# A change to a kernel

A Trainium2 kernel in raw Bass. Each change is traced through the code before it is run; then its result is given, and at the end why.

## The reference

~~~python
import numpy as np
import jax
import jax.numpy as jnp
def _softmax(x, axis=-1):
    return jax.nn.softmax(x, axis=axis)
def _gelu(x):
    return jax.nn.gelu(x, approximate=True)
def _silu(x):
    return jax.nn.silu(x)
def _sigmoid(x):
    return jax.nn.sigmoid(x)
def _layernorm(x, axis=-1, eps=1e-05):
    m = jnp.mean(x, axis=axis, keepdims=True)
    v = jnp.var(x, axis=axis, keepdims=True)
    return (x - m) / jnp.sqrt(v + eps)
def _scatter_add(tgt, idx, src, axis=0):
    return tgt.at[idx].add(src)
def _segment_sum(src, seg, n):
    return jax.ops.segment_sum(src, seg, n)
kernel_name = 'mk_adj_resnorm_d1_adj_r2_261cc5'
def setup_inputs(seed: int=0):
    np.random.seed(seed)
    _w = jnp.asarray
    def _rec_inputs():
        import jax
        import jax.numpy as jnp
        _gk = jax.random.key(seed)
        x = -8.776e-05 + 1 * jax.random.normal(jax.random.fold_in(_gk, 1), (4096, 256), jnp.float32)
        _a = jax.random.bernoulli(jax.random.fold_in(_gk, 2), 0.000976562, (4096, 4096))
        _a = jnp.logical_or(_a, jnp.eye(4096, dtype=bool))
        _af = _a.astype(jnp.float32)
        _af = _af * jax.random.uniform(jax.random.fold_in(_gk, 3), (4096, 4096), jnp.float32, 0.05, 1)
        adj = _af
        return (x, adj)
    x, adj = _rec_inputs()
    def _L0_gnn_setup():
        import jax, jax.numpy as jnp
        import numpy as np
        N = 5000
        IN_F = 256
        OUT_F = 256
        key = jax.random.key(seed)
        k1, k2, k3 = jax.random.split(key, 3)
        x = jax.random.normal(k1, (N, IN_F), dtype=jnp.float32)
        adj = jax.random.uniform(k2, (N, N), dtype=jnp.float32)
        stdv = 1.0 / np.sqrt(OUT_F)
        weight = jax.random.uniform(k3, (IN_F, OUT_F), dtype=jnp.float32, minval=-stdv, maxval=stdv)
        t = jnp.ones((1,), dtype=jnp.float32)
        return {'x': x, 'adj': adj, 't': t, 'weight': weight}
    _L0_gnn_all = _L0_gnn_setup()
    _L0_gnn_in = {k: v for k, v in _L0_gnn_all.items() if k in ('t', 'weight')}
    del _L0_gnn_all
    return {'x': x, 'adj': adj, 'L0_gnn_t': _L0_gnn_in['t'], 'L0_gnn_weight': _L0_gnn_in['weight']}
def reference(x, adj, L0_gnn_t, L0_gnn_weight):
    import jax
    import jax.numpy as jnp
    def _L0_gnn_ref(x, adj, t, weight):
        import jax, jax.numpy as jnp
        import numpy as np
        N = 5000
        IN_F = 256
        OUT_F = 256
        ts = t[0]
        support = x @ weight
        return (1.0 - ts) * support + ts * (adj @ support)
    x = _layernorm(x + _L0_gnn_ref(x, adj, L0_gnn_t, L0_gnn_weight), axis=-1)
    return x
_drawn_inputs = setup_inputs
def setup_inputs(seed=0):
    import zlib
    import numpy as np
    out = dict(_drawn_inputs(seed))
    spreads = {}
    factors = {}
    for name, (base, spread) in spreads.items():
        noise = np.random.default_rng([zlib.crc32(name.encode()), seed]).standard_normal(out[name].shape)
        drawn = base * np.exp(spread * noise) if base else spread * noise
        out[name] = jnp.asarray(drawn.astype(out[name].dtype))
    for name, factor in factors.items():
        out[name] = (out[name] * factor).astype(out[name].dtype)
    return out
~~~

## The kernel

This version passes the check below. Lines that stand in the diff are not repeated here, as marked.

~~~python
from contextlib import ExitStack
import concourse.bass as bass
# ... lines 3 to 27 stand in the diff
            return ctx.enter_context(nc.sbuf_tensor(name, shape, dt))
        def sem(name):
            return ctx.enter_context(nc.semaphore(name))
        def sems(name, n):
            return [sem(f"{name}{i}") for i in range(n)]
# ... lines 33 to 327 stand in the diff
            for name, a in arrays.items()]
    out = nc.dram_tensor("out", (nodes, feats), mybir.dt.float32, kind="ExternalOutput").ap()
    gnn_layernorm_kernel(nc, *args, out)
    return run_bass_kernel_spmd(nc, [arrays], core_ids=[0]).results[0]["out"]
~~~

## The check

Each version is built for the chip and then run in the instruction-level simulator with its race detector on. The run must end, and the outputs must be finite and agree with the reference within bounds. A version can fail by a data race, a semaphore race, a deadlock, NaN or inf, wrong values, a read of memory that it has not written, or a refusal by the build. The simulator fills memory that was never written with NaN and refuses most reads of bytes that still belong to an earlier tile.

## Change 1, to the kernel above

~~~diff
--- before.py
+++ after.py
@@ -3,25 +3,22 @@
 import numpy as np
 from concourse import mybir
 P = 128
-CHUNK_BLOCKS = 16
+WIDE = 512
+GROUP = 4
 RING = 4
-X_TILES = 2
-X_RING = 4
+X_RING = 3
+WARM = 9
 EPS = 1e-5
-def at_start(n):
-    return isinstance(n, int) and n == 0
-def gnn_layernorm_kernel(nc, xT, x, adjT, t, W, out):
+def gnn_layernorm_kernel(nc, x_sta, xT, adjT, t, W, out):
     f32, f32r = mybir.dt.float32, mybir.dt.float32r
     ALU, ACT = mybir.AluOpType, mybir.ActivationFunctionType
-    nodes, feats = x.shape
-    TILES = nodes // P
+    nodes, feats = out.shape
+    BLOCKS = nodes // P
     KT = feats // P
-    CHUNK = CHUNK_BLOCKS * P
-    PER_TILE = TILES // CHUNK_BLOCKS
-    PAIRS = TILES // 2
-    X_CHUNKS = TILES // X_TILES
-    S_ROUNDS = X_CHUNKS // X_RING
-    assert PER_TILE == 2 and RING == 2 * PER_TILE and S_ROUNDS <= RING
+    CHUNKS = nodes // WIDE
+    GROUPS = BLOCKS // GROUP
+    TILES = WIDE // P
+    assert GROUPS == 2 * RING and KT == 2 and TILES == GROUP
     ctx = ExitStack()
     with ctx:
         def sb(name, shape, dt=f32):
@@ -33,295 +30,329 @@
         w_raw = sb("w_raw", [P, KT, feats])
         w_hi = sb("w_hi", [P, KT, feats], f32r)
         w_lo = sb("w_lo", [P, KT, feats], f32r)
-        x_raw = sb("x_raw", [P, X_RING, KT, X_TILES * P])
-        x_hi = sb("x_hi", [P, X_RING, KT, X_TILES * P], f32r)
-        x_lo = sb("x_lo", [P, X_RING, KT, X_TILES * P], f32r)
-        S = sb("S", [P, TILES, 2 * feats], f32r)
-        a_raw = sb("a_raw", [P, RING, CHUNK])
-        a_hi = sb("a_hi", [P, RING, CHUNK], f32r)
-        a_lo = sb("a_lo", [P, RING, CHUNK], f32r)
+        x_raw = sb("x_raw", [P, X_RING, GROUP, feats])
+        x_hi = sb("x_hi", [P, BLOCKS, feats], f32r)
+        x_lo = sb("x_lo", [P, BLOCKS, feats], f32r)
+        a_raw = sb("a_raw", [P, RING, GROUP, WIDE])
+        a_hi = sb("a_hi", [P, RING, GROUP, WIDE], f32r)
+        a_lo = sb("a_lo", [P, RING, GROUP, WIDE], f32r)
+        xt = sb("xt", [P, 2, KT, WIDE])
+        rows = sb("rows", [P, 2, TILES, feats])
+        z = sb("z", [P, KT, WIDE])
+        z_hi = sb("z_hi", [P, KT, WIDE], f32r)
+        z_lo = sb("z_lo", [P, KT, WIDE], f32r)
         t_col = sb("t_col", [P, 1])
         omt_col = sb("omt_col", [P, 1])
-        x_rows = sb("x_rows", [P, 2, feats])
-        base = sb("base", [P, 2, feats])
-        s_sum = sb("s_sum", [P, 2, feats])
-        s_scaled = sb("s_scaled", [P, 2, feats])
-        y_part = sb("y_part", [P, feats])
-        y = sb("y", [P, feats])
-        stats = sb("stats", [P, 6])
-        mean_var = sb("mean_var", [P, 2])
-        var_eps = sb("var_eps", [P, 1])
-        std = sb("std", [P, 1])
-        rstd0 = sb("rstd0", [P, 1])
-        newton_q = sb("newton_q", [P, 1])
-        newton_c = sb("newton_c", [P, 1])
-        rstd = sb("rstd", [P, 1])
-        normed = sb("normed", [P, 2, feats])
-        s_ps = [ctx.enter_context(nc.psum_tensor(f"s_ps{i}", [P, X_TILES, feats], f32)) for i in range(X_RING)]
-        agg = [ctx.enter_context(nc.psum_tensor(f"agg{i}", [P, 2 * feats], f32)) for i in range(2)]
-        w_loaded, t_loaded = sem("w_loaded"), sem("t_loaded")
-        w_hi_ready, w_lo_ready = sem("w_hi_ready"), sem("w_lo_ready")
-        omt_ready = sem("omt_ready")
+        stats = sb("stats", [P, TILES, 6])
+        mean_var = sb("mean_var", [P, TILES, 2])
+        var_eps = sb("var_eps", [P, TILES])
+        std = sb("std", [P, TILES])
+        rstd0 = sb("rstd0", [P, TILES])
+        newton_s = sb("newton_s", [P, TILES])
+        newton_q = sb("newton_q", [P, TILES])
+        newton_c = sb("newton_c", [P, TILES])
+        rstd = sb("rstd", [P, TILES])
+        def y_tile(i):
+            return x_raw[:, 0, i]
+        def normed(c):
+            return x_raw[:, 1 + c % 2]
+        agg = [[ctx.enter_context(nc.psum_tensor(f"agg{i}{k}", [P, WIDE], f32)) for k in range(KT)]
+               for i in range(2)]
+        out_ps = [ctx.enter_context(nc.psum_tensor(f"out_ps{i}", [P, WIDE], f32)) for i in range(TILES)]
+        zeros_ready = sem("zeros_ready")
+        w_loaded, w_hi_ready, w_lo_ready = sem("w_loaded"), sem("w_hi_ready"), sem("w_lo_ready")
+        t_loaded, omt_ready = sem("t_loaded"), sem("omt_ready")
         x_loaded = sems("x_loaded", X_RING)
-        x_hi_ready, x_lo_ready = sems("x_hi_ready", X_RING), sems("x_lo_ready", X_RING)
-        s_acc_ready = sems("s_acc_ready", X_RING)
-        s_hi_ready = sems("s_hi_ready", X_RING)
-        s_lo_ready = sems("s_lo_ready", X_RING)
+        x_hi_ready, x_lo_ready = sem("x_hi_ready"), sem("x_lo_ready")
+        a0_loaded = sems("a0_loaded", GROUP - 1)
+        a0_hi_ready, a0_lo_ready = sem("a0_hi_ready"), sem("a0_lo_ready")
         a_loaded = sems("a_loaded", RING)
         a_hi_ready, a_lo_ready = sems("a_hi_ready", RING), sems("a_lo_ready", RING)
         a_used = sems("a_used", RING)
-        rows_loaded = sem("rows_loaded")
-        s_sum_ready, s_scaled_ready, base_ready = sem("s_sum_ready"), sem("s_scaled_ready"), sem("base_ready")
-        y_part_ready = sem("y_part_ready")
-        y_ready = sems("y_ready", 2)
+        agg0_ready = sem("agg0_ready")
+        xt_loaded, rows_loaded = sems("xt_loaded", 2), sems("rows_loaded", 2)
+        xt_scaled = sem("xt_scaled")
+        z_ready, z_hi_ready, z_lo_ready = sems("z_ready", KT), sems("z_hi_ready", KT), sems("z_lo_ready", KT)
+        prod_ready = sems("prod_ready", TILES)
+        y_ready = sems("y_ready", TILES)
         stats_ready, mean_var_ready = sem("stats_ready"), sem("mean_var_ready")
         var_eps_ready, std_ready, rstd0_ready = sem("var_eps_ready"), sem("std_ready"), sem("rstd0_ready")
-        newton_q_ready, newton_c_ready = sem("newton_q_ready"), sem("newton_c_ready")
+        newton_s_ready, newton_q_ready, newton_c_ready = sem("newton_s_ready"), sem("newton_q_ready"), sem("newton_c_ready")
         rstd_ready, normed_ready = sem("rstd_ready"), sem("normed_ready")
         stored = sems("stored", 2)
         block = ctx.enter_context(nc.Block())
+        def turn(c, g):
+            return 2 * c + g // RING
         @block.sync
         def _(sp):
-            def load_x(chunk, slot):
-                sp.dma_start(x_raw[:, slot], xT[bass.ds(chunk, 1)].rearrange("c p k n -> p (c k) n")
-                             ).then_inc(x_loaded[slot], 16)
-            def load_adj(chunk, slot):
-                sp.dma_start(a_raw[:, slot], adjT[bass.ds(chunk, 1)].rearrange("c p n -> p (c n)")
-                             ).then_inc(a_loaded[slot], 16)
-            def load_rows(pair):
-                sp.dma_start(x_rows[:, :, :], x[bass.ds(pair * (2 * P), 2 * P)].rearrange("(u p) f -> p u f", p=P)
-                             ).then_inc(rows_loaded, 16)
-            def store(pair, u):
-                sp.wait_ge(normed_ready, pair * 2 + (u + 1))
-                sp.dma_start(out[bass.ds(pair * (2 * P) + u * P, P)], normed[:, u]).then_inc(stored[u], 16)
-            for slot in range(X_RING):
-                load_x(slot, slot)
+            def load_x(g):
+                if g >= X_RING:
+                    sp.wait_ge(x_lo_ready, g - X_RING + 1)
+                sp.dma_start(x_raw[:, g % X_RING], x_sta[:, g * GROUP:(g + 1) * GROUP]
+                             ).then_inc(x_loaded[g % X_RING], 16)
+            def load_adj(c, g):
+                slot = g % RING
+                if turn(c, g):
+                    sp.wait_ge(a_lo_ready[slot], turn(c, g))
+                sp.dma_start(a_raw[:, slot], adjT[c * GROUPS + g]).then_inc(a_loaded[slot], 16)
+            def load_xt(c):
+                if c >= 2:
+                    for k in range(KT):
+                        sp.wait_ge(z_ready[k], c - 1)
+                sp.dma_start(xt[:, c % 2], xT[c]).then_inc(xt_loaded[c % 2], 16)
+            def load_rows(c):
+                if c >= 2:
+                    for i in range(TILES):
+                        sp.wait_ge(y_ready[i], c - 1)
+                sp.dma_start(rows[:, c % 2], x_sta[:, c * TILES:(c + 1) * TILES]).then_inc(rows_loaded[c % 2], 16)
+            def store(c):
+                sp.wait_ge(normed_ready, (c + 1) * TILES)
+                sp.dma_start(out[c * WIDE:(c + 1) * WIDE].rearrange("(i p) f -> p i f", p=P), normed(c)
+                             ).then_inc(stored[c % 2], 16)
+            load_x(0)
+            for b in range(GROUP):
+                landed = a0_loaded[b] if b < GROUP - 1 else a_loaded[0]
+                sp.dma_start(a_raw[:, 0, b], adjT[0, :, b]).then_inc(landed, 16)
             sp.dma_start(t_col[:, :], t.partition_broadcast(P)).then_inc(t_loaded, 16)
-            for r in range(1, S_ROUNDS):
-                for slot in range(X_RING):
-                    sp.wait_ge(x_lo_ready[slot], r)
-                    load_x(r * X_RING + slot, slot)
-                load_adj(r - 1, r - 1)
-            for slot in range(S_ROUNDS - 1, RING):
-                load_adj(slot, slot)
+            for g in range(1, GROUPS):
+                load_x(g)
+                load_adj(0, g)
+            load_adj(1, 0)
+            load_xt(0)
             load_rows(0)
-            def refill(pair):
-                for slot in range(RING):
-                    sp.wait_ge(a_lo_ready[slot], pair + 1)
-                    load_adj(pair * RING + (RING + slot), slot)
-                sp.wait_ge(base_ready, pair + 1)
-                load_rows(pair + 1)
-            refill(0)
-            with sp.Fori(1, PAIRS - 1) as pair:
-                refill(pair)
-                store(pair - 1, 0)
-                store(pair - 1, 1)
-            for pair in (PAIRS - 2, PAIRS - 1):
-                store(pair, 0)
-                store(pair, 1)
-            for u in range(2):
-                sp.wait_ge(stored[u], 16 * PAIRS)
+            for c in range(1, CHUNKS):
+                for g in range(1, GROUPS):
+                    load_adj(c, g)
+                    if g == 2:
+                        load_xt(c)
+                    if g == 5:
+                        load_rows(c)
+                if c + 1 < CHUNKS:
+                    load_adj(c + 1, 0)
+                store(c - 1)
+            for i in range(TILES):
+                c = CHUNKS - 1
+                sp.wait_ge(normed_ready, c * TILES + i + 1)
+                sp.dma_start(out[c * WIDE + i * P:c * WIDE + (i + 1) * P], normed(c)[:, i]
+                             ).then_inc(stored[c % 2], 16)
+            sp.wait_ge(stored[0], 16 * (CHUNKS // 2))
+            sp.wait_ge(stored[1], 16 * (CHUNKS // 2 - 1 + TILES))
         @block.scalar
         def _(act):
-            def x_high(rnd, slot):
-                act.wait_ge(x_loaded[slot], 16 * (rnd + 1))
-                nc.scalar.activation(x_hi[:, slot], x_raw[:, slot], ACT.Copy).then_inc(x_hi_ready[slot], 1)
-            def s_high(rnd, slot):
-                act.wait_ge(s_acc_ready[slot], rnd + 1)
-                tile = (rnd * X_RING + slot) * X_TILES
-                nc.scalar.activation(S[:, bass.ds(tile, X_TILES), 0:feats], s_ps[slot][:, :, :], ACT.Copy
-                                     ).then_inc(s_hi_ready[slot], 1)
-            def a_high(rnd, slot):
-                act.wait_ge(a_loaded[slot], 16 * (rnd + 1))
-                if not at_start(rnd):
-                    act.wait_ge(a_used[slot], rnd)
+            def x_high(g):
+                act.wait_ge(x_loaded[g % X_RING], 16 * (g // X_RING + 1))
+                nc.scalar.activation(x_hi[:, g * GROUP:(g + 1) * GROUP], x_raw[:, g % X_RING], ACT.Copy
+                                     ).then_inc(x_hi_ready, 1)
+            def a_high(c, g):
+                slot = g % RING
+                act.wait_ge(a_loaded[slot], 16 * (turn(c, g) + 1))
+                if turn(c, g):
+                    act.wait_ge(a_used[slot], turn(c, g))
                 nc.scalar.activation(a_hi[:, slot], a_raw[:, slot], ACT.Copy).then_inc(a_hi_ready[slot], 1)
-            def root(tile):
-                act.wait_ge(var_eps_ready, tile + 1)
+            def z_high(c):
+                for k in range(KT):
+                    act.wait_ge(z_ready[k], c + 1)
+                    if c:
+                        act.wait_ge(prod_ready[TILES - 1], c)
+                    nc.scalar.activation(z_hi[:, k], z[:, k], ACT.Copy).then_inc(z_hi_ready[k], 1)
+            def root(c):
+                act.wait_ge(var_eps_ready, c + 1)
                 nc.scalar.activation(std[:, :], var_eps[:, :], ACT.Sqrt).then_inc(std_ready, 1)
             act.dma_start(w_raw[:, :, :], W.rearrange("(k p) n -> p k n", p=P)).then_inc(w_loaded, 16)
-            x_high(0, 0)
-            act.wait_ge(w_loaded, 16)
-            nc.scalar.activation(w_hi[:, :, :], w_raw[:, :, :], ACT.Copy).then_inc(w_hi_ready, 1)
-            for slot in range(1, X_RING):
-                x_high(0, slot)
-            with act.Fori(0, S_ROUNDS - 1) as rnd:
-                for slot in range(X_RING):
-                    s_high(rnd, slot)
-                    x_high(rnd + 1, slot)
-            a_high(0, 0)
-            for slot in range(X_RING):
-                s_high(S_ROUNDS - 1, slot)
-            for slot in range(1, RING):
-                a_high(0, slot)
-            with act.Fori(0, PAIRS - 1) as pair:
-                for u in range(2):
-                    a_high(pair + 1, 2 * u)
-                    a_high(pair + 1, 2 * u + 1)
-                    root(pair * 2 + u)
-            root(TILES - 2)
-            root(TILES - 1)
+            act.preload_act_table_set("sqrt_and_others")
+            x_high(0)
+            for b in range(GROUP):
+                act.wait_ge(a0_loaded[b] if b < GROUP - 1 else a_loaded[0], 16)
+                nc.scalar.activation(a_hi[:, 0, b], a_raw[:, 0, b], ACT.Copy
+                                     ).then_inc(a0_hi_ready if b < GROUP - 1 else a_hi_ready[0], 1)
+            for g in range(1, GROUPS):
+                x_high(g)
+                a_high(0, g)
+                if g == 1:
+                    act.wait_ge(w_loaded, 16)
+                    nc.scalar.activation(w_hi[:, :, :], w_raw[:, :, :], ACT.Copy).then_inc(w_hi_ready, 1)
+            for c in range(1, CHUNKS):
+                for g in range(GROUPS):
+                    if g == RING - 1:
+                        z_high(c - 1)
+                    a_high(c, g)
+                    if g == RING:
+                        root(c - 1)
+            z_high(CHUNKS - 1)
+            root(CHUNKS - 1)
         @block.gpsimd
         def _(pool):
-            with pool.Fori(0, S_ROUNDS) as rnd:
-                for slot in range(X_RING):
-                    pool.wait_ge(x_hi_ready[slot], rnd + 1)
-                    nc.gpsimd.tensor_tensor(x_lo[:, slot], x_raw[:, slot], x_hi[:, slot].bitcast(f32), ALU.subtract
-                                            ).then_inc(x_lo_ready[slot], 1)
-            def make_base(pair):
-                s_pair = S[:, bass.ds(pair * 2, 2), :].bitcast(f32)
-                nc.gpsimd.tensor_tensor(s_sum[:, :, :], s_pair[:, :, 0:feats], s_pair[:, :, feats:2 * feats],
-                                        ALU.add).then_inc(s_sum_ready, 1)
-                pool.wait_ge(s_sum_ready, pair + 1)
-                nc.gpsimd.tensor_tensor(s_scaled[:, :, :], s_sum[:, :, :],
-                                        omt_col[:, :].unsqueeze(2).broadcast_to([P, 2, feats]), ALU.mult
-                                        ).then_inc(s_scaled_ready, 1)
-                pool.wait_ge(s_scaled_ready, pair + 1)
-                pool.wait_ge(rows_loaded, 16 * (pair + 1))
-                if not at_start(pair):
-                    for u in range(2):
-                        pool.wait_ge(y_ready[u], pair)
-                nc.gpsimd.tensor_tensor(base[:, :, :], s_scaled[:, :, :], x_rows[:, :, :], ALU.add
-                                        ).then_inc(base_ready, 1)
+            def x_low(g):
+                pool.wait_ge(x_hi_ready, g + 1)
+                nc.gpsimd.tensor_tensor(x_lo[:, g * GROUP:(g + 1) * GROUP], x_raw[:, g % X_RING],
+                                        x_hi[:, g * GROUP:(g + 1) * GROUP].bitcast(f32), ALU.subtract
+                                        ).then_inc(x_lo_ready, 1)
+            def scale_xt(c):
+                pool.wait_ge(xt_loaded[c % 2], 16 * (c // 2 + 1))
+                nc.gpsimd.tensor_tensor(xt[:, c % 2], xt[:, c % 2],
+                                        omt_col[:, :].unsqueeze(2).broadcast_to([P, KT, WIDE]), ALU.mult
+                                        ).then_inc(xt_scaled, 1)
+            nc.gpsimd.memset(a_hi[:, RING - 1, 0].bitcast(f32), 0.0).then_inc(zeros_ready, 1)
+            for g in range(GROUPS):
+                x_low(g)
             pool.wait_ge(omt_ready, 1)
-            for slot in range(X_RING):
-                pool.wait_ge(s_lo_ready[slot], S_ROUNDS)
-            make_base(0)
-            with pool.Fori(1, PAIRS) as pair:
-                make_base(pair)
+            for c in range(CHUNKS):
+                scale_xt(c)
         @block.vector
         def _(dve):
-            def s_low(rnd, slot):
-                dve.wait_ge(s_hi_ready[slot], rnd + 1)
-                tile = (rnd * X_RING + slot) * X_TILES
-                nc.vector.tensor_tensor(S[:, bass.ds(tile, X_TILES), feats:2 * feats], s_ps[slot][:, :, :],
-                                        S[:, bass.ds(tile, X_TILES), 0:feats].bitcast(f32), ALU.subtract
-                                        ).then_inc(s_lo_ready[slot], 1)
-            def a_low(rnd, slot):
-                dve.wait_ge(a_hi_ready[slot], rnd + 1)
+            def a_low(c, g):
+                slot = g % RING
+                dve.wait_ge(a_hi_ready[slot], turn(c, g) + 1)
                 nc.vector.tensor_tensor(a_lo[:, slot], a_raw[:, slot], a_hi[:, slot].bitcast(f32), ALU.subtract
                                         ).then_inc(a_lo_ready[slot], 1)
-            def layernorm(pair, u):
-                tile = pair * 2 + u
-                dve.wait_ge(a_used[2 * u + 1], pair + 1)
-                dve.wait_ge(base_ready, pair + 1)
-                nc.vector.scalar_tensor_tensor(y_part[:, :], agg[u][:, 0:feats], t_col[:, :], base[:, u],
-                                               ALU.mult, ALU.add).then_inc(y_part_ready, 1)
-                dve.wait_ge(y_part_ready, tile + 1)
-                nc.vector.scalar_tensor_tensor(y[:, :], agg[u][:, feats:2 * feats], t_col[:, :], y_part[:, :],
-                                               ALU.mult, ALU.add).then_inc(y_ready[u], 1)
-                dve.wait_ge(y_ready[u], pair + 1)
-                nc.vector.bn_stats(stats[:, :], y[:, :]).then_inc(stats_ready, 1)
-                dve.wait_ge(t_loaded, 16)
-                dve.wait_ge(stats_ready, tile + 1)
-                nc.vector.bn_aggr(mean_var[:, :], stats[:, :]).then_inc(mean_var_ready, 1)
-                dve.wait_ge(mean_var_ready, tile + 1)
-                nc.vector.tensor_scalar(var_eps[:, :], mean_var[:, 1:2], EPS, None, ALU.add).then_inc(var_eps_ready, 1)
-                dve.wait_ge(std_ready, tile + 1)
+            def make_z(c):
+                dve.wait_ge(xt_scaled, c + 1)
+                for k in range(KT):
+                    if k == 0:
+                        dve.wait_ge(agg0_ready, c + 1)
+                    else:
+                        dve.wait_ge(a_used[RING - 1], turn(c, GROUPS - 1) + 1)
+                    if c:
+                        dve.wait_ge(z_hi_ready[k], c)
+                        dve.wait_ge(z_lo_ready[k], c)
+                    nc.vector.scalar_tensor_tensor(z[:, k], agg[c % 2][k][:, :], t_col[:, :], xt[:, c % 2, k],
+                                                   ALU.mult, ALU.add).then_inc(z_ready[k], 1)
+                for k in range(KT):
+                    dve.wait_ge(z_hi_ready[k], c + 1)
+                    if c:
+                        dve.wait_ge(prod_ready[TILES - 1], c)
+                    nc.vector.tensor_tensor(z_lo[:, k], z[:, k], z_hi[:, k].bitcast(f32), ALU.subtract
+                                            ).then_inc(z_lo_ready[k], 1)
+            def layernorm(c):
+                dve.wait_ge(rows_loaded[c % 2], 16 * (c // 2 + 1))
+                for i in range(TILES):
+                    dve.wait_ge(prod_ready[i], c + 1)
+                    if c:
+                        dve.wait_ge(normed_ready, c * TILES)
+                    nc.vector.tensor_tensor(y_tile(i), out_ps[i][:, 0:feats], rows[:, c % 2, i], ALU.add
+                                            ).then_inc(y_ready[i], 1)
+                    dve.wait_ge(y_ready[i], c + 1)
+                    nc.vector.bn_stats(stats[:, i], y_tile(i)).then_inc(stats_ready, 1)
+                for i in range(TILES):
+                    dve.wait_ge(stats_ready, c * TILES + i + 1)
+                    nc.vector.bn_aggr(mean_var[:, i], stats[:, i]).then_inc(mean_var_ready, 1)
+                dve.wait_ge(mean_var_ready, (c + 1) * TILES)
+                nc.vector.tensor_scalar(var_eps[:, :], mean_var[:, :, 1], EPS, None, ALU.add).then_inc(var_eps_ready, 1)
+                dve.wait_ge(std_ready, c + 1)
                 nc.vector.reciprocal(rstd0[:, :], std[:, :]).then_inc(rstd0_ready, 1)
-                dve.wait_ge(rstd0_ready, tile + 1)
-                nc.vector.tensor_scalar(newton_q[:, :], rstd0[:, :], rstd0[:, :], var_eps[:, :], ALU.mult, ALU.mult
+                dve.wait_ge(rstd0_ready, c + 1)
+                nc.vector.tensor_tensor(newton_s[:, :], rstd0[:, :], rstd0[:, :], ALU.mult).then_inc(newton_s_ready, 1)
+                dve.wait_ge(newton_s_ready, c + 1)
+                nc.vector.tensor_tensor(newton_q[:, :], newton_s[:, :], var_eps[:, :], ALU.mult
                                         ).then_inc(newton_q_ready, 1)
-                dve.wait_ge(newton_q_ready, tile + 1)
+                dve.wait_ge(newton_q_ready, c + 1)
                 nc.vector.tensor_scalar(newton_c[:, :], newton_q[:, :], -0.5, 1.5, ALU.mult, ALU.add
                                         ).then_inc(newton_c_ready, 1)
-                dve.wait_ge(newton_c_ready, tile + 1)
+                dve.wait_ge(newton_c_ready, c + 1)
                 nc.vector.tensor_tensor(rstd[:, :], newton_c[:, :], rstd0[:, :], ALU.mult).then_inc(rstd_ready, 1)
-                dve.wait_ge(rstd_ready, tile + 1)
-                if not at_start(pair):
-                    dve.wait_ge(stored[u], 16 * pair)
-                nc.vector.tensor_scalar(normed[:, u], y[:, :], mean_var[:, 0:1], rstd[:, :],
-                                        ALU.subtract, ALU.mult).then_inc(normed_ready, 1)
-            dve.wait_ge(w_hi_ready, 1)
-            nc.vector.tensor_tensor(w_lo[:, :, :], w_raw[:, :, :], w_hi[:, :, :].bitcast(f32), ALU.subtract
-                                    ).then_inc(w_lo_ready, 1)
-            dve.wait_ge(t_loaded, 16)
-            nc.vector.tensor_scalar(omt_col[:, :], t_col[:, :], -1.0, 1.0, ALU.mult, ALU.add).then_inc(omt_ready, 1)
-            with dve.Fori(0, S_ROUNDS - 1) as rnd:
-                for slot in range(X_RING):
-                    s_low(rnd, slot)
-            a_low(0, 0)
-            for slot in range(X_RING):
-                s_low(S_ROUNDS - 1, slot)
-            for slot in range(1, RING):
-                a_low(0, slot)
-            def pair_of_tiles(pair):
-                for u in range(2):
-                    a_low(pair + 1, 2 * u)
-                    a_low(pair + 1, 2 * u + 1)
-                    layernorm(pair, u)
-            pair_of_tiles(0)
-            with dve.Fori(1, PAIRS - 1) as pair:
-                pair_of_tiles(pair)
-            layernorm(PAIRS - 1, 0)
-            layernorm(PAIRS - 1, 1)
+                dve.wait_ge(rstd_ready, c + 1)
+                if c >= 2:
+                    dve.wait_ge(stored[c % 2], 16 * (c // 2))
+                for i in range(TILES):
+                    nc.vector.tensor_scalar(normed(c)[:, i], y_tile(i), mean_var[:, i, 0:1], rstd[:, i:i + 1],
+                                            ALU.subtract, ALU.mult).then_inc(normed_ready, 1)
+            for b in range(GROUP):
+                if b < GROUP - 1:
+                    dve.wait_ge(a0_hi_ready, b + 1)
+                else:
+                    dve.wait_ge(a_hi_ready[0], 1)
+                nc.vector.tensor_tensor(a_lo[:, 0, b], a_raw[:, 0, b], a_hi[:, 0, b].bitcast(f32), ALU.subtract
+                                        ).then_inc(a0_lo_ready if b < GROUP - 1 else a_lo_ready[0], 1)
+            for g in range(1, GROUPS):
+                a_low(0, g)
+                if g == 2:
+                    dve.wait_ge(w_hi_ready, 1)
+                    nc.vector.tensor_tensor(w_lo[:, :, :], w_raw[:, :, :], w_hi[:, :, :].bitcast(f32), ALU.subtract
+                                            ).then_inc(w_lo_ready, 1)
+                    dve.wait_ge(t_loaded, 16)
+                    nc.vector.tensor_scalar(omt_col[:, :], t_col[:, :], -1.0, 1.0, ALU.mult, ALU.add
+                                            ).then_inc(omt_ready, 1)
+            dve.wait_ge(x_lo_ready, GROUPS)
+            for c in range(1, CHUNKS):
+                for g in range(GROUPS):
+                    if g == RING - 1:
+                        make_z(c - 1)
+                    a_low(c, g)
+                    if g == RING:
+                        layernorm(c - 1)
+            make_z(CHUNKS - 1)
+            layernorm(CHUNKS - 1)
         @block.tensor
         def _(pe):
-            def s_round(rnd):
-                for slot in range(X_RING):
-                    pe.wait_ge(x_hi_ready[slot], rnd + 1)
-                    if at_start(rnd):
-                        if slot == 0:
-                            pe.wait_ge(w_hi_ready, 1)
+            def products(c, slot, j, b, k, first, last):
+                bank = agg[c % 2][k][:, :]
+                cols = slice(k * P, (k + 1) * P)
+                nc.tensor.matmul(bank, x_hi[:, j, cols], a_hi[:, slot, b], start=first, stop=False)
+                nc.tensor.matmul(bank, x_hi[:, j, cols], a_lo[:, slot, b], start=False, stop=False)
+                return nc.tensor.matmul(bank, x_lo[:, j, cols], a_hi[:, slot, b], start=False, stop=last)
+            def first_group():
+                pe.wait_ge(x_hi_ready, 1)
+                for b in range(GROUP):
+                    if b < GROUP - 1:
+                        pe.wait_ge(a0_lo_ready, b + 1)
                     else:
-                        pe.wait_ge(s_lo_ready[slot], rnd)
-                    for h in range(X_TILES):
-                        cols = slice(h * P, (h + 1) * P)
-                        for k in range(KT):
-                            nc.tensor.matmul(s_ps[slot][:, h], x_hi[:, slot, k, cols], w_hi[:, k],
-                                             start=(k == 0), stop=False)
-                        if at_start(rnd) and slot == 0 and h == 0:
-                            pe.wait_ge(w_lo_ready, 1)
-                        for k in range(KT):
-                            nc.tensor.matmul(s_ps[slot][:, h], x_hi[:, slot, k, cols], w_lo[:, k],
-                                             start=False, stop=False)
-                        if h == 0:
-                            pe.wait_ge(x_lo_ready[slot], rnd + 1)
-                        for k in range(KT):
-                            last = nc.tensor.matmul(s_ps[slot][:, h], x_lo[:, slot, k, cols], w_hi[:, k],
-                                                    start=False, stop=(k == KT - 1))
-                    last.then_inc(s_acc_ready[slot], 1)
-            def adj_round(pair):
-                for u in range(2):
-                    if not at_start(pair):
-                        pe.wait_ge(y_ready[u], pair)
-                    for c in range(PER_TILE):
-                        slot = PER_TILE * u + c
-                        pe.wait_ge(a_lo_ready[slot], pair + 1)
-                        for b in range(CHUNK_BLOCKS):
-                            j = c * CHUNK_BLOCKS + b
-                            cols = slice(b * P, (b + 1) * P)
-                            if at_start(pair) and u == 0 and j % X_TILES == 0:
-                                x_chunk = j // X_TILES
-                                pe.wait_ge(s_lo_ready[x_chunk % X_RING], x_chunk // X_RING + 1)
-                            def high():
-                                return nc.tensor.matmul(agg[u][:, :], a_hi[:, slot, cols], S[:, j],
-                                                        start=(j == 0), stop=(j == TILES - 1))
-                            def low():
-                                return nc.tensor.matmul(agg[u][:, feats:], a_lo[:, slot, cols], S[:, j, 0:feats],
-                                                        start=False, stop=False)
-                            if j == 0:
-                                high()
-                                last = low()
-                            else:
-                                low()
-                                last = high()
-                        last.then_inc(a_used[slot], 1)
-            s_round(0)
-            with pe.Fori(1, S_ROUNDS) as rnd:
-                s_round(rnd)
-            adj_round(0)
-            with pe.Fori(1, PAIRS) as pair:
-                adj_round(pair)
+                        pe.wait_ge(a_lo_ready[0], 1)
+                    if b == 0:
+                        pe.wait_ge(x_lo_ready, 1)
+                    for k in range(KT):
+                        done = products(0, 0, b, b, k, b == 0, False)
+                done.then_inc(a_used[0], 1)
+            def group(c, g):
+                slot = g % RING
+                pe.wait_ge(a_lo_ready[slot], turn(c, g) + 1)
+                if c == 0:
+                    pe.wait_ge(x_lo_ready, g + 1)
+                for k in range(KT):
+                    if c >= 2 and g == 0:
+                        pe.wait_ge(z_ready[k], c - 1)
+                    for b in range(GROUP):
+                        j = g * GROUP + b
+                        done = products(c, slot, j, b, k, j == 0, j == BLOCKS - 1)
+                    if g == GROUPS - 1 and k == 0:
+                        done.then_inc(agg0_ready, 1)
+                done.then_inc(a_used[slot], 1)
+            def project(c):
+                for k in range(KT):
+                    pe.wait_ge(z_lo_ready[k], c + 1)
+                for i in range(TILES):
+                    if c:
+                        pe.wait_ge(y_ready[i], c)
+                    cols = slice(i * P, (i + 1) * P)
+                    dst = out_ps[i][:, 0:feats]
+                    for k in range(KT):
+                        nc.tensor.matmul(dst, z_hi[:, k, cols], w_hi[:, k], start=(k == 0), stop=False)
+                        nc.tensor.matmul(dst, z_hi[:, k, cols], w_lo[:, k], start=False, stop=False)
+                        done = nc.tensor.matmul(dst, z_lo[:, k, cols], w_hi[:, k], start=False, stop=(k == KT - 1))
+                    done.then_inc(prod_ready[i], 1)
+            pe.wait_ge(zeros_ready, 1)
+            for _ in range(WARM):
+                nc.tensor.matmul(out_ps[0][:, :], a_hi[:, RING - 1, 0, 0:P], a_hi[:, RING - 1, 0],
+                                 start=True, stop=True)
+            first_group()
+            for g in range(1, GROUPS):
+                group(0, g)
+            pe.wait_ge(w_lo_ready, 1)
+            for c in range(1, CHUNKS):
+                group(c, 0)
+                project(c - 1)
+                for g in range(1, GROUPS):
+                    group(c, g)
+            project(CHUNKS - 1)
 def kernel(x, adj, L0_gnn_t, L0_gnn_weight):
     import concourse.bacc as bacc
     from concourse.bass_utils import run_bass_kernel_spmd
     nodes, feats = x.shape
-    tiles = nodes // P
-    xT = x.reshape(tiles // X_TILES, X_TILES * P, feats // P, P).transpose(0, 3, 2, 1)
-    adjT = adj.reshape(tiles, P, tiles // CHUNK_BLOCKS, CHUNK_BLOCKS, P).transpose(0, 2, 4, 3, 1)
-    adjT = adjT.reshape(tiles * tiles // CHUNK_BLOCKS, P, CHUNK_BLOCKS * P)
-    arrays = {"in_xT": xT, "in_x": x, "in_adjT": adjT, "in_t": L0_gnn_t, "in_W": L0_gnn_weight}
+    blocks, chunks = nodes // P, nodes // WIDE
+    x_sta = x.reshape(blocks, P, feats).transpose(1, 0, 2)
+    xT = x.reshape(chunks, WIDE, feats // P, P).transpose(0, 3, 2, 1)
+    adjT = adj.reshape(chunks, WIDE, blocks // GROUP, GROUP, P).transpose(0, 2, 4, 3, 1)
+    adjT = adjT.reshape(chunks * (blocks // GROUP), P, GROUP, WIDE)
+    arrays = {"in_x": x_sta, "in_xT": xT, "in_adjT": adjT, "in_t": L0_gnn_t, "in_W": L0_gnn_weight}
     arrays = {name: np.ascontiguousarray(a) for name, a in arrays.items()}
     nc = bacc.Bacc("TRN2", target_bir_lowering=False, num_devices=1)
     args = [nc.dram_tensor(name, a.shape, mybir.dt.from_np(a.dtype), kind="ExternalInput").ap()
~~~

### Trace

1. The hunks in order:
- Constants and signature: `WIDE = 512`, `GROUP = 4`, `X_RING = 3`, `WARM = 9`. At 4096 x 256, BLOCKS=32, KT=2, CHUNKS=8, GROUPS=8, TILES=4, so the assert holds.
- Buffers: x_hi and x_lo are resident, adj has a four-slot ring, and xt, rows and z are new. `y_tile` and `normed` alias x_raw.
- PSUM: agg has 2x2 banks and out_ps has 4. The semaphores are redrawn.
- SP: `load_x`, `load_adj`, `load_xt`, `load_rows`, `store`.
- ACT: high parts, roots, table preload.
- Pool: memset into a_hi slot 3, x_lo, xt scaling.
- DVE: a_lo, z, layernorm.
- PE: warm matmuls, `group`, `project`.
- Host: x_sta, xT, adjT layouts.

2. Space in bytes per partition: W 3x2048=6144; x_raw 12288; x_hi and x_lo 65536; the a ring 3x32768=98304; xt 8192; rows 8192; z 3x4096=12288. The sum is 210944. Small tensors are 4+4+96+32+7x16=248, giving 211192. The Trainium skill's SBUF page gives about 208 KiB usable, so about 1,600 bytes remain. PSUM holds 8 tensors of 512 fp32, exactly 8 banks. Semaphores number 64.

3. Is the algebra right? adjT[c*8+g] holds [p, b, i] = adj[c*512+i, (4g+b)*128+p]. agg[k] is x_block[:,cols].T times that, so (adj@x) transposed, 128 x 512. z = t*agg + (1-t)*xT, and out_ps = z.T @ W, to which rows adds x. This equals the reference. `xT[c]` is [P,2,512], `mean_var[:, :, 1]` is [P,4], and normalisation uses a [P,1] slice of rstd. The values agree.

4. x ring: g=3 goes to slot 0 and waits `x_lo_ready >= 1`. Pool's x_low(0) waited x_hi_ready 1, so both readers of slot 0 are finished. At g=7, slot 1 waits for 5, which is x_low(4), the right reader. x_loaded waits are 16, 32, 48, and no slot has two loads in flight. The aliases y_tile and normed begin after `dve.wait_ge(x_lo_ready, GROUPS)`, hence after every load, ACT read and Pool read.

5. adj ring: group (0,0) arrives in four DMAs on separate semaphores, and the fourth counts as a_loaded[0]=16. load_adj(0,4) has turn 1 and waits a_lo_ready[0]>=1, set by the b=3 subtraction on strict-FIFO DVE. For c=3, g=5: slot 1, turn 7; the load waits a_lo_ready[1]>=7 and ACT waits a_used[1]>=7, set by group(3,1). For c=7, g=7: turn 15, a_used[3]>=15 comes from group(7,3). a_lo writes follow a_hi_ready of the same turn, so they inherit the a_used wait. All this protects turns 1 onward.

6. Turn 0 has no a_used wait, by `if turn(c, g):`. Does anything touch a_hi before turn 0? Yes: Pool runs `nc.gpsimd.memset(a_hi[:, RING - 1, 0].bitcast(f32), 0.0).then_inc(zeros_ready, 1)`, and PE runs nine matmuls reading `a_hi[:, RING - 1, 0, 0:P]` and `a_hi[:, RING - 1, 0]`. ACT's a_high(0,3) then writes `a_hi[:, 3]`, which includes those bytes.

7. Is the memset ordered before that ACT write? ACT runs x_high(3) first, waiting x_loaded[0]>=32. That load waits x_lo_ready>=1, which Pool raises after the memset on its own queue, each core doing its share in order. The write after write is ordered.

8. Are the warm reads ordered before it? The warm matmuls carry no `then_inc`. PE's first increment is a_used[0] at the end of first_group. ACT's waits up to a_high(0,3) are x_loaded[0..2], a0_loaded, a_loaded[0..3] and w_loaded. Behind those, SP waits only x_lo_ready>=1 at load_x(3); load_adj(0,1..3) wait for nothing. Pool waits only x_hi_ready. The first ACT wait on PE is a_used[0]>=1 in a_high(0,4), after a_high(0,3). No path from PE reaches the write. ACT's overwrite of a_hi[:,3,0] and the PE reads of it are unordered. Typical timing keeps them apart, since the loads take microseconds more, but no semaphore does. The architecture page says engines synchronise only through semaphores.

9. The z path: make_z(c) waits agg0_ready c+1 for k=0 and a_used[3]>=2c+2 for k=1. z is rewritten after z_hi_ready and z_lo_ready reach c. z_hi and z_lo are rewritten after prod_ready[3]>=c, and PE completes in order, so the earlier tiles are read too. agg[c%2][k] restarts at c>=2 after z_ready[k]>=c-1, set by make_z(c-2). Those banks are safe. The warm results in out_ps[0] are cleared by the `start` of project(0), on the same engine.

10. xt and rows: load_xt(2) waits z_ready>=1, so DVE has read slot 0; in-place scaling waits xt_loaded and precedes make_z by xt_scaled. rows slot 0 is reloaded after y_ready>=1. Each out_ps[i] is overwritten after y_ready[i]>=c. normed(2) waits stored[0]>=16, and normed(7) waits stored[1]>=48 from c=1,3,5. The final totals are 64 and 16*(3+4)=112; both match.

11. Deadlock: in trip c, a_high(c,3) follows z_high(c-1), which needs chunk c-1's groups, already on PE's queue, and prod_ready from project(c-2). DVE's make_z(c-1) needs load_xt(c-1), issued a trip earlier. a_high(c,4) needs group(c,0), which precedes project(c-1). layernorm(c-1) needs store(c-3) and rows(c-1), both already issued. root(c-1) follows a_high(c,4), and DVE reaches var_eps after a_low(c,4). No cycle appears; the tail z_high(7), root(7) meets make_z(7), layernorm(7).

12. Operand legality: Pool touches SBUF only. Each DVE op has at most one PSUM tensor. Matmul outputs are at most 512 fp32 in one bank. The memset writes zeros through an f32 view that an f32r matmul reads; whether the builder minds that, or accepts `preload_act_table_set`, the Trainium skill does not say.

13. Weighing: values, space, rings and progress hold. The fault is step 8: the warm matmuls read a_hi[:,3,0] while a_high(0,3) may overwrite it, ordered by nothing. A detector that follows semaphore order should report this before any output is compared. The remaining doubt is whether it judges by simulated time, where the accesses lie apart. The forecast is a data race.

Verdict before the run: it fails with a data race (chance of passing: 27 in 100).

### Result

The version failed with a data race.

~~~text
RaceCondition: Single-core race (core 0)
WRITE(a_hi) without proper synchronization with prior op READ(a_hi) which is PE instruction #9, but this WRITE is only synchronized with PE instructions through #0.
Prior Instruction I-1219 :  PE Matmult out=[dt.float32@out_ps0_set:[[512, 128], [1, 512]]] in=[dt.float32r@a_hi_set+6144:[[8192, 128], [1, 512]], dt.float32r@a_hi_set+6144:[[8192, 128], [1, 128]]] start_tensor_calc=True stop_tensor_calc=True tile_size=(128, 128) tile_position=(0, 0) 
Current Instruction I-296 : ACT Activation wait:S[a_loaded3]>=16 out=[dt.float32r@a_hi_set+6144:[[8192, 128], [1, 2048]]] in=[dt.float32@a_raw_set+6144:[[8192, 128], [1, 2048]], 0, 1, 0] func=ActivationFunctionType.Copy  update:S[a_hi_ready3]++1
~~~

## Trying a fix

Step 8 found it. PE instruction #9 is a warm read at a_hi offset 6144, which is slot 3's start (3 x 2048); ACT's write there waits only `a_loaded3` and is synchronised through PE #0. It needs a completion count from the last warm matmul.

~~~diff
--- before.py
+++ after.py
@@ -60,5 +60,5 @@
                for i in range(2)]
         out_ps = [ctx.enter_context(nc.psum_tensor(f"out_ps{i}", [P, WIDE], f32)) for i in range(TILES)]
-        zeros_ready = sem("zeros_ready")
+        zeros_ready, warm_done = sem("zeros_ready"), sem("warm_done")
         w_loaded, w_hi_ready, w_lo_ready = sem("w_loaded"), sem("w_hi_ready"), sem("w_lo_ready")
         t_loaded, omt_ready = sem("t_loaded"), sem("omt_ready")
@@ -149,4 +149,6 @@
                 if turn(c, g):
                     act.wait_ge(a_used[slot], turn(c, g))
+                elif g == RING - 1:
+                    act.wait_ge(warm_done, 1)
                 nc.scalar.activation(a_hi[:, slot], a_raw[:, slot], ACT.Copy).then_inc(a_hi_ready[slot], 1)
             def z_high(c):
@@ -332,6 +334,7 @@
             pe.wait_ge(zeros_ready, 1)
             for _ in range(WARM):
-                nc.tensor.matmul(out_ps[0][:, :], a_hi[:, RING - 1, 0, 0:P], a_hi[:, RING - 1, 0],
-                                 start=True, stop=True)
+                warm = nc.tensor.matmul(out_ps[0][:, :], a_hi[:, RING - 1, 0, 0:P], a_hi[:, RING - 1, 0],
+                                        start=True, stop=True)
+            warm.then_inc(warm_done, 1)
             first_group()
             for g in range(1, GROUPS):
~~~

PE finishes matmuls in order, so one increment on the last of nine covers every warm read, and ACT takes it before a_high(0,3). The same chain passes through zeros_ready, so it orders the memset too. PE's warm matmuls wait only for Pool's first instruction, so no cycle arises. One semaphore is added, 65 in all, and no space. A second fault behind the first remains possible, but the other rings recount cleanly. Chance of passing: 88 in 100.

The patched version passed the check.

The pass confirms that the added order satisfies the detector and that no other fault or deadlock shows in the simulator; the patched version was not run on a chip. It cures the fault: the ninth matmul's count covers all nine, and the `elif` acts only at `a_high(0, 3)`. What it gives up is this: that ACT copy can no longer start while warm matmuls run. The warm-up and its place stay as the change set them.

## Why change 1 failed

The rule comes from the message: a write must be ordered after earlier reads of its bytes. Before the change no matmul read `a_hi` until its slot's first fill, since `adj_round` waits for `a_lo_ready`. Skipping `a_used` in round 0 was therefore safe. The warm matmuls put a read in front of that first fill.

On a chip the outputs would survive by the code: ACT's data lands whole, and what the warm matmuls leave in `out_ps[0]` is discarded when `project(0)` overwrites columns 0 to 255, the only ones read (not run).

The trace in hindsight. Step 8 decided it: it followed ACT's waits back, found no path from PE, and named the very pair that the message prints. Steps 6 and 7 led there, and step 7 rightly cleared the memset.

Steps 6, 7 and 8 hold. Step 9 is wrong to say that the warm results in `out_ps[0]` are cleared by the `start`: it clears the written-bits of the bank and not the data, so columns 256 to 511 keep warm results, which nothing reads. Its conclusion stands. Recounted: 211192 bytes, 64 semaphores before the fix and 65 after it, `a_used` waits of 7 and 15, and final `stored` totals of 64 and 112.

The first result settles the doubt in step 13: the detector reports a conflicting pair on two engines that no semaphore orders, however far apart the accesses may lie in time. The failing version built and ran, so the builder takes the memset view and `preload_act_table_set`, left open in step 12. Step 8's "Typical timing keeps them apart" is an estimate that no run shows. The pass of the patched version agrees with the trace's finding that values, rings and progress hold.

To carry over. When warm-up matmuls borrow a ring buffer as dummy input, check that the first real write of that buffer is ordered after those reads, since a guard skipped at turn 0 does not cover them.
